# A change to a kernel

A Trainium2 kernel in raw Bass. Each change is traced through the code before it is run; then its result is given, and at the end why.

## The inputs

From the reference program:

~~~python
kernel_name = 'mk_gnn_preln_d4_gnn_r32_cd4fd2'
~~~

The reference program's inputs, by name, type and shape:

~~~text
x: float32 [3125, 64]
src: int32 [53125]
dst: int32 [53125]
edge_attr_64: float32 [53125, 64]
edge_weight: float32 [53125]
L1_gnn_W: float32 [64, 64]
L1_gnn_b: float32 [64]
L2_gnn_W_self: float32 [64, 64]
L2_gnn_W_neigh: float32 [64, 64]
L3_gnn_msg_W1: float32 [192, 128]
L3_gnn_msg_b1: float32 [128]
L3_gnn_msg_W2: float32 [128, 64]
L3_gnn_msg_b2: float32 [64]
L3_gnn_node_W1: float32 [128, 128]
L3_gnn_node_b1: float32 [128]
L3_gnn_node_W2: float32 [128, 64]
L3_gnn_node_b2: float32 [64]
L3_gnn_ln_scale: float32 [64]
L3_gnn_ln_offset: float32 [64]
~~~

## The kernel

This version passes the check below. Parts that the changes do not touch are left out, as marked.

~~~python
from contextlib import ExitStack
import concourse.bass as bass
from concourse import mybir
F32 = mybir.dt.float32
F16 = mybir.dt.float16
BF16 = mybir.dt.bfloat16
I32 = mybir.dt.int32
ALU = mybir.AluOpType
ACT = mybir.ActivationFunctionType
AX = mybir.AxisListType
N = 3125
E = 53125
D = 64
HID = 128
P = 128
NC = -(-N // P)
# ... lines 17 to 21 left out
G = 4
Q = 4
IT = T // (G * Q)
ROUNDS = -(-NC // 4)
# ... lines 26 to 34 left out
PC = NC * PW
PS = 8
# ... lines 37 to 42 left out
TK = T + KC
NOWHERE = 4000
NO_KEY = 512
GW = 42
RP = 3 * GW
SPAN = 4 * P
HIGH = -(-N // SPAN)
# ... lines 50 to 53 left out
SCALE = 1024.0
# ... lines 55 to 61 left out
IT1 = 12
NB = (T - IT1 * Q * G) // (2 * PS)
# ... lines 64 to 67 left out
SUMS1 = Q * IT1 + PS * NB
# ... lines 69 to 87 left out
GP = 125
PASS_DEG, PASS_L0, PASS_L1, PASS_L2, PASS_L3 = 0, 1, 4, 5, 6
NPASS = 7
def general_path(nc, sem, base_row, x, src, dst, edge_attr, edge_weight, w1, b1, w2s, w2n, mw1, mb1, mw2, mb2,
                 nw1, nb1, nw2, nb2, ln_scale, ln_offset, out):
    with ExitStack() as ctx:
        def sb(name, shape, dt=F32):
            return ctx.enter_context(nc.sbuf_tensor(name, shape, dt))
# ... lines 96 to 103 left out
        drel = sb("general_drel", [P, 4 * P])
        src_i = sb("general_src_i", [P, 4 * P], I32)
        wcol = sb("general_wcol", [P, 4 * P])
        ident = sb("general_ident", [P, P])
# ... lines 108 to 120 left out
        mb1_sb = sb("general_mb1_sb", [HID, 1])
        mw2_sb = sb("general_mw2_sb", [HID, D])
# ... lines 123 to 127 left out
        b1_bc = sb("general_b1_bc", [P, D])
# ... lines 129 to 139 left out
        deg = sb("general_deg", [GP, NC, 2])
# ... lines 141 to 157 left out
        hid_t = sb("general_hid_t", [HID, 2, G * P])
        msg = sb("general_msg", [P, 2, G, D])
        big = ctx.enter_context(nc.psum_tensor("general_big", [P, 4, 512], F32))
        seg = ctx.enter_context(nc.psum_tensor("general_seg", [P, 4, 512], F32))
        big_nodes = big[:, :, :].rearrange("p a b -> p (a b)")[0:GP, 0:NC * D].rearrange("p (c d) -> p c d", d=D)
        ld_edges, ld_x, ld_w = sem("ld_edges"), sem("ld_x"), sem("ld_w")
        fills = sem("fills")
        pads = sem("pads")
# ... lines 166 to 169 left out
        seg_done = [sem(f"seg_done{q}") for q in range(Q)]
# ... lines 171 to 177 left out
        hid_ready = [sem(f"hid_ready{r}") for r in range(2)]
        msg_done = [sem(f"msg_done{r}") for r in range(2)]
        msg_ready = [sem(f"msg_ready{r}") for r in range(2)]
        acc_step = sem("acc_step")
        dve_chain = sem("dve_chain")
        pool_chain = sem("pool_chain")
        acc_cleared = sem("acc_cleared")
# ... lines 185 to 188 left out
        ev = sem
# ... lines 190 to 350 left out
        def on_tensor(pe):
# ... lines 352 to 439 left out
            with pe.Fori(0, IT) as it:
                for s in range(Q + 3):
# ... lines 442 to 473 left out
                    if s >= 3:
                        q = s - 3
                        r, k = q % 2, it * 2 + q // 2
                        pe.wait_ge(msg_ready[r], 1 + k + 1)
                        pe.wait_ge(onehot_ready[q], n0 + it + 1)
                        pe.wait_ge(acc_step, Q * G - G + PASS_L3 * T + it * (Q * G) + q * G)
# ... lines 480 to 482 left out
                        op.then_inc(seg_done[q], 1)
            pe.wait_ge(acc_step, Q * G + NPASS * T)
# ... lines 485 to 499 left out
        def on_vector(dve):
            dve.sem_inc(acc_step, Q * G)
# ... lines 502 to 528 left out
            def edge_pass(n, weighted=False, acc=acc_t, rows=D, l3=False):
                with dve.Fori(0, IT) as it:
                    for q in range(Q):
                        base = it * (Q * G) + q * G
                        dve.wait_ge(seg_done[q], 1 + n * IT + it)
# ... lines 534 to 544 left out
                    for q in range(Q):
# ... lines 546 to 550 left out
                        dve.wait_ge(seg_done[q], 1 + n * IT + it + 1)
                        for j in range(G):
                            dve.wait_ge(acc_step, Q * G + n * T + base + j)
                            window = acc[:, bass.ds(nodes[j], W)]
                            dve.tensor_tensor(window, window, seg[0:rows, bank, j * W:(j + 1) * W], ALU.add).then_inc(acc_step, 1)
            dve.wait_ge(ld_edges, 9 * 16)
            dve.tensor_copy(src_t[:, :, :], raw_src[:, :, :]).then_inc(ev("src_t_ready"), 1)
            dve.tensor_tensor(drel_t[:, :, :], raw_dst[:, :, :], raw_dst[:, :, 0:1].broadcast_to([P, 4, P]), ALU.subtract).then_inc(ev("drel_t_ready"), 1)
            dve.wait_ge(ev("cols_ps"), 3)
            dve.tensor_copy(drel[:, :], big[:, 0, :]).then_inc(ev("edge_cols"), 1)
# ... lines 561 to 564 left out
            dve.tensor_copy(w2s_t[:, :], big[0:D, 3, 0:D]).then_inc(ev("w2_t"), 1)
            dve.tensor_copy(w2n_t[:, :], big[0:D, 3, D:2 * D]).then_inc(ev("w2_t"), 1)
            dve.wait_ge(ev("w2_t"), 2)
            dve.wait_ge(ld_x, 16)
            dve.wait_ge(fills, 7)
# ... lines 570 to 572 left out
            dve.wait_ge(ev("deg_ps"), 1)
# ... lines 574 to 610 left out
            for k in range(ROUNDS):
                chunks = min(4, NC - 4 * k)
                dve.wait_ge(ev("conv1_ps"), k + 1)
                dve.tensor_copy(h_t[:, 4 * k:4 * k + chunks, :],
                                seg[0:D, k % 4, 0:chunks * GP].rearrange("d (c p) -> d c p", p=GP)).then_inc(ev("conv1_t"), 1)
# ... lines 616 to 623 left out
            dve.sem_inc(ev("h_L2"), 1)
# ... lines 625 to 629 left out
            dve.wait_ge(ev("neigh_out"), 1)
# ... lines 631 to 647 left out
def dense_path(nc, sem, base_row, pair_row, x, src, dst, edge_attr, edge_weight, w1, b1, w2s, w2n, mw1, mb1, mw2, mb2,
               nw1, nb1, nw2, nb2, ln_scale, ln_offset, out):
    with ExitStack() as ctx:
        def sb(name, shape, dt=F32):
            return ctx.enter_context(nc.sbuf_tensor(name, shape, dt))
# ... lines 653 to 660 left out
        def carve(phase, n):
            at = carved[phase]
            carved[phase] = at + n
            assert at + n <= NC * AW // 2
            return a_words[:, at:at + n]
# ... lines 666 to 677 left out
        drel = sb("drel", [P, TK])
        src_i = sb("src_i", [P, TK], I32)
        wcol = sb("wcol", [P, TK])
        ident = sb("ident", [P, P])
# ... lines 682 to 685 left out
        iota_r = sb("iota_r", [P, PC], F16)
# ... lines 687 to 689 left out
        w2_t = sb("w2_t", [2 * D, D])
        b1_bc = sb("b1_bc", [P, D])
# ... lines 692 to 699 left out
        deg = sb("deg", [P, NC, 4])
# ... lines 701 to 717 left out
        nb = h_nb[:, :, 0:D]
# ... lines 719 to 735 left out
        assert keys_at // 2 + THR <= KEYS and N + GW <= NPAD <= KEYS and RP <= P
# ... lines 737 to 748 left out
        X = carve("l3", Q * G * 2 * D).rearrange("p (q j d) -> p q j d", q=Q, j=G)
        onehot3 = carve("l3", Q * G * GW).rearrange("p (q j w) -> p q j w", q=Q, j=G)
        onehot_t = carve("l3", Q * G * P // 2)[0:RP, :].bitcast(BF16).rearrange("p (q e) -> p q e", q=Q)
# ... lines 752 to 759 stand in the diff
        keys = carve("l3", NM * P // 2).bitcast(F16).rearrange("p (u e) -> p u e", u=NM)
        hot_low = carve("l3", NM * 2 * P).bitcast(F16).rearrange("p (u m e) -> p u m e", u=NM, m=4)
        chunk_of = carve("l3", NM * (HIGH + 1)).rearrange("p (u s) -> p u s", u=NM)[:, :, 0:HIGH]
        picked = carve("l3", HIGH * D).rearrange("p (s f) -> p s f", f=D)
        iota_4 = carve("l3", 4)
        y1_t = carve("l3", 4 * P)
        squares = carve("l3", D)
        mw1_se = carve("l3", HID)
# ... lines 768 to 775 stand in the diff
        nb2_bc = carve("l3", D)
        scale_bc = carve("l3", D)
        offset_bc = carve("l3", D)
# ... lines 779 to 806 left out
        big = ctx.enter_context(nc.psum_tensor("big", [P, 4, 512], F32))
        seg = ctx.enter_context(nc.psum_tensor("seg", [P, 4, 512], F32))
        big_nodes = big[:, :, :].rearrange("p a b -> p (a b)")[:, 0:NC * D].rearrange("p (c d) -> p c d", d=D)
        banks = [big[:, b, :] for b in range(4)] + [seg[:, b, :] for b in range(4)]
        ld_edges, ld_x, ld_w, ld_l3 = sem("dense_ld_edges"), sem("dense_ld_x"), sem("dense_ld_w"), sem("ld_l3")
        fills = sem("dense_fills")
        pads = sem("dense_pads")
# ... lines 814 to 821 left out
        seg_done = [sem(f"seg_done{q}") for q in range(Q)]
# ... lines 823 to 829 left out
        hid_ready = [sem(f"hid_ready{r}") for r in range(2)]
        msg_done = [sem(f"msg_done{r}") for r in range(2)]
        msg_ready = [sem(f"msg_ready{r}") for r in range(2)]
        acc_step = sem("acc_step")
# ... lines 834 to 838 left out
        ev = sem
# ... lines 840 to 857 left out
        def load_rows(eng, raw, flat):
            raw = raw.rearrange("p (c e) -> p c e", e=P)
            eng.dma_start(raw[:, 0:3, :], flat[0:3 * P * P].rearrange("(c p e) -> p c e", p=P, e=P)).then_inc(ld_edges, 16)
            eng.dma_start(raw[0:FULL - 3 * P, 3, :], flat[3 * P * P:FULL * P].rearrange("(p e) -> p e", e=P)).then_inc(ld_edges, 16)
            eng.dma_start(raw[FULL - 3 * P:T - 3 * P, 3, 0:TAIL], flat[FULL * P:E].rearrange("(p e) -> p e", p=1)).then_inc(ld_edges, 16)
        def load_edges(sp):
            sp.wait_ge(pads, 4)
            load_rows(sp, raw_dst, dst)
            load_rows(sp, raw_src, src)
            for c in range(4):
                groups = min(P // G, GROUPS - c * P // G)
                sp.dma_start(group_base[0:groups * G, c:c + 1],
                             bass.AP(dst.tensor, c * P * P, [[G * P, groups], [0, G], [1, 1]]),
                             allow_slow_non_contiguous=True).then_inc(ld_edges, 16)
            sp.dma_start(xs[:, 0:NC - 1, :], x[0:(NC - 1) * P, :].rearrange("(c p) d -> p c d", p=P)).then_inc(ld_x, 16)
            sp.wait_ge(ev("x_padded"), 1)
            sp.dma_start(xs[0:LASTN, NC - 1, :], x[(NC - 1) * P:N, :]).then_inc(ld_x, 16)
            for a, b in ((w1_sb[:, :], w1), (w2_cat[:, 0:D], w2n), (w2_cat[:, D:2 * D], w2s),
                         (b1_bc[:, :], b1.partition_broadcast(P))):
                sp.dma_start(a, b).then_inc(ld_w, 16)
        def early_done(eng):
            eng.wait_ge(ld_edges, 13 * 16)
            eng.wait_ge(bases_loaded, 8 * 16)
            eng.wait_ge(ld_x, 32)
            eng.wait_ge(ld_w, 16 * 4)
            eng.wait_ge(fills, FILLS)
        def load_bases(act):
            act.wait_ge(pads, 4)
# ... lines 886 to 895 left out
            act.wait_ge(fills, FILLS - 1)
            nc.scalar.copy(st_d[:, 0:1], ones[:, :]).then_inc(fills, 1)
        def on_sync(sp):
            for many, rows, flat in ((1, drel_16, drel_flat), (2, low_16, low_flat)):
                sp.wait_ge(ev("rows_16_ready"), many)
# ... lines 901 to 908 left out
            sp.wait_ge(ev("applied"), NB)
            sp.wait_ge(ev("spilled"), 16)
            for k in range(ROUNDS):
# ... lines 912 to 918 stand in the diff
            sp.dma_start(mw1_r, mw1[D:2 * D, :]).then_inc(ev("mw1_r_loaded"), 16)
            for a, b in ((mw1_se[0:D, :], mw1[0:D, :]), (mw1_se[D:2 * D, :], mw1[2 * D:3 * D, :]),
                         (mb1_sb, mb1.rearrange("(p a) -> p a", a=1)), (mw2_sb, mw2),
                         (nw1_ah[0:D, :], nw1[D:2 * D, :]), (nw1_ah[D:2 * D, :], nw1[0:D, :]),
# ... lines 923 to 929 stand in the diff
            def load_keys(m, tile, u):
                sp.wait_ge(senders_ready, m + 1)
                sp.dma_start(keys[:, u, :], low_flat[bass.ds(tile * P, P)].partition_broadcast(P)).then_inc(keys_loaded[u], 16)
# ... lines 933 to 936 left out
            def edge_loads(it, q, base, edges):
                sp.wait_ge(hid_done[q % 2], 1 + 2 * it + q // 2)
                if edges == G * P:
                    sp.dma_start(X[:, q, :, D:2 * D],
                                 edge_attr[bass.ds(base * P, G * P), :].rearrange("(j e) d -> e j d", e=P)).then_inc(edges_loaded[q], 16)
# ... lines 942 to 948 left out
                sp.dma_start(drel_bc[:, q, :], drel_flat[bass.ds(base * P, G * P)].partition_broadcast(RP)).then_inc(drel_loaded[q], 16)
            def node_loads(q, base):
                node = load_nodes(sp, base_row, base, 1, N - 1)[0]
                sp.dma_start(prw[:, q, :], pr_table[bass.ds(node, GW), :].rearrange("r (k h) -> (r k) h", k=3)).then_inc(prw_loaded[q], 16)
            sp.wait_ge(drel_stored, 64)
            sp.wait_ge(ev("x_cleared"), 1)
# ... lines 955 to 983 left out
        def pad_edges(pool):
            pool.memset(raw_dst[:, 3 * P:4 * P], NOWHERE).then_inc(pads, 1)
            pool.memset(raw_src[:, 3 * P:4 * P], 0).then_inc(pads, 1)
            pool.memset(raw_w[:, 3 * P:4 * P], 0.0).then_inc(pads, 1)
            pool.memset(group_base, 0)
            pool.memset(pair_base, 0)
            pool.memset(next_base, NOWHERE).then_inc(pads, 1)
            pool.memset(xs[:, NC - 1, :], 0.0).then_inc(ev("x_padded"), 1)
            pool.memset(ident[:, :], 0.0).then_inc(ev("ident_cleared"), 1)
            pool.wait_ge(ev("ident_cleared"), 1)
            pool.affine_select(out=ident[:, :], in_=ident[:, :], compare_op=ALU.not_equal, fill=1.0,
                               base=0, pattern=[[-1, P]], channel_multiplier=1).then_inc(fills, 1)
            for tile, pattern, per_partition in (
                    (starts, [[SUB, THR]], 0), (iota_p[:, :], [[1, 1]], 1), (iota_8[:, :, :], [[1, P], [0, 8]], 0),
                    (iota_43[:, :], [[1, 1]], 43), (iota_r[:, :], [[1, PC]], 0), (chunk_start[:, :], [[P, NC]], 0)):
                pool.iota(tile, pattern, base=0, channel_multiplier=per_partition,
                          allow_small_or_imprecise_dtypes=True).then_inc(fills, 1)
            pool.memset(ones[:, :], 1.0).then_inc(fills, 1)
            pool.memset(hot_l[:, 1, :, :], 0.0).then_inc(fills, 1)
        def on_gpsimd(pool):
# ... lines 1004 to 1008 left out
            def gathers(g, row, slot_free):
                pool.wait_ge(table_stored, 32 * (g + 1))
                with pool.Fori(0, (IT1, IT)[g]) as it:
                    for q in range(Q):
                        pool.wait_ge(idx_ready[q], g * IT1 + it + 1)
# ... lines 1014 to 1021 left out
            def rows_summed(it, q):
                pool.wait_ge(seg_done[q], 1 + it)
            def rows_transposed(it, q):
                pool.wait_ge(transposed[q % 2], 1 + 2 * it + q // 2)
            pool.wait_ge(ld_edges, 13 * 16)
# ... lines 1027 to 1050 left out
            def chunk_distance(c):
                firsts = load_nodes(pool, first_row, c * SUBS, SUBS, T)
                pool.wait_ge(hot_d_ready, c)
                for u in range(SUBS):
                    pool.tensor_tensor(rel[:, u * KS:(u + 1) * KS], dst_c[:, bass.ds(firsts[u], KS)],
                                       chunk_start[:, bass.ds(c, 1)].broadcast_to([P, KS]), ALU.subtract).then_inc(ev("rel_ready"), 1)
                pool.wait_ge(hot_d_used, c)
                for u in range(SUBS):
                    pool.tensor_copy(w_near[:, u * KS:(u + 1) * KS, :], w_parts[:, bass.ds(firsts[u], KS), :]).then_inc(ev("w_near_ready"), 1)
            chunk_distance(0)
# ... lines 1061 to 1070 stand in the diff
            peeled = NODES_LAG
            def one_step(it, s, first, last):
                for lag, f in stages:
                    if first <= s - lag < last:
                        f(it + (s - lag) // Q, (s - lag) % Q)
            for s in range(peeled * Q):
                one_step(0, s, 0, GROUPS)
            with eng.Fori(peeled, IT) as it:
                for s in range(Q):
                    one_step(it, s, -longest, Q)
            for s in range(longest):
                one_step(IT, s, -longest, 0)
                between(s)
        def nodes_done(it, q, at):
            return q == at and not (isinstance(it, int) and it < NODES_LAG)
        def copy_idx(it, q):
            nc.scalar.copy(idx[:, q, :], src_i[:, bass.ds(it * (Q * G) + q * G, G)]).then_inc(idx_ready[q], 1)
        def on_scalar(act):
            for free in x_t_ready + hid_ready + msg_ready:
                act.sem_inc(free, 1)
            act.sem_inc(window_kept, 4)
            act.wait_ge(ld_edges, 13 * 16)
            nc.scalar.copy(dst_t, raw_dst).then_inc(ev("dst_t_ready"), 1)
            act.wait_ge(ev("drel_t_ready"), 1)
            nc.scalar.copy(drel_16, drel_t).then_inc(ev("rows_16_ready"), 1)
# ... lines 1096 to 1098 left out
            act.wait_ge(ev("src_low_ready"), 1)
            nc.scalar.copy(low_16, src_low).then_inc(ev("rows_16_ready"), 1)
# ... lines 1101 to 1104 left out
            nc.scalar.copy(w2_t[:, :], banks[7][:, 0:D]).then_inc(ev("edge_cols"), 1)
# ... lines 1106 to 1108 left out
            def keep_windows(it, degrees):
                bases = load_nodes(act, pair_row, it * PS, PS, N - 1)
                for k in range(PS):
                    act.wait_ge(window_built, it * PS + (PS + 1 + k))
                    act.wait_ge(window_kept, it * PS + (k + 4))
                    nc.scalar.copy(A[:, :, bass.ds(bases[k], PW)],
                                   big[:, k % 4, 0:PC].rearrange("p (s d) -> p s d", d=PW)).then_inc(window_kept, 1)
                    if degrees and k == PS - 2:
                        act.wait_ge(hot_d_used, it)
                        nc.scalar.copy(deg[:, bass.ds(it - 1, 1), :], seg[:, 0:1, 0:4]).then_inc(ev("deg_kept"), 1)
# ... lines 1119 to 1123 left out
            def copy_turned2(k):
                n = min(4, NC - 4 * k) * P
                act.wait_ge(ev("h_ps_L2"), k + 1)
# ... lines 1127 to 1136 stand in the diff
                    act.wait_ge(ev("sums_ps"), n * ROUNDS + k + 1)
                    if n * ROUNDS + k >= 2:
                        act.wait_ge(ev("sums_nodes"), n * ROUNDS + k - 1)
                    nc.scalar.activation(sums_t[:, k % 2, 0:cols], seg[:, 2 + k % 2, 0:cols], ACT.Copy,
                                         scale=1.0 / SCALE).then_inc(ev("sums_t"), 1)
# ... lines 1142 to 1148 left out
            for k in range(ROUNDS):
                n = min(4, NC - 4 * k) * P
                act.wait_ge(ev("conv1_ps"), k + 1)
                nc.scalar.copy(acc_t[:, 4 * k * P:4 * k * P + n], seg[0:D, k % 2, 0:n]).then_inc(ev("conv1_t"), 1)
            def next_idx1(it, q):
                act.wait_ge(seg_done[q], 1 + it)
# ... lines 1155 to 1170 left out
            for q in range(Q):
                act.wait_ge(seg_done[q], 1 + IT1)
# ... lines 1173 to 1177 left out
            def copy_h(k):
                n = min(4, NC - 4 * k) * P
                act.wait_ge(ev("h_ps_L3"), k + 1)
                nc.scalar.copy(acc_mem[:, 4 * k * P:4 * k * P + n], seg[:, k % 4, 0:n]).then_inc(ev("h_t_L3"), 1)
# ... lines 1182 to 1192 left out
                copy_h(k)
            pr_high(3)
            for k in range(ROUNDS):
# ... lines 1196 to 1203 stand in the diff
                act.wait_ge(transposed[q % 2], 1 + 2 * it + q // 2)
                copy_idx(it, q)
            def copy_rows(it, q):
                r, k = q % 2, it * 2 + q // 2
                act.wait_ge(transposed[r], k + 3)
                act.wait_ge(hid_done[r], k + 2)
                nc.scalar.copy(x_t[:, r, :], big[:, r, :]).then_inc(x_t_ready[r], 1)
# ... lines 1211 to 1224 stand in the diff
            for free in seg_done + hid_done + msg_done:
                pe.sem_inc(free, 1)
            for free in hid_done:
# ... lines 1228 to 1232 left out
            pe.wait_ge(fills, FILLS)
            def turn_rows0(b, t, name):
                pe.wait_ge(ev(name + "_ready"), 1)
                for c in range(4):
                    op = nc.tensor.transpose(banks[b][:, c * P:(c + 1) * P], t[:, c * P:(c + 1) * P], ident[:, :])
# ... lines 1238 to 1251 left out
            pe.wait_ge(ld_w, 16 * 4)
            pe.wait_ge(ev("ranges_ready"), 1)
            nc.tensor.transpose(banks[7][:, 0:D], w2_cat[:, :], ident[0:D, 0:D]).then_inc(ev("w2_ps"), 1)
# ... lines 1255 to 1282 left out
            def turn2(k):
# ... lines 1284 to 1288 left out
                op.then_inc(ev("h_ps_L2"), 1)
# ... lines 1290 to 1295 left out
            def dense_sums(n):
# ... lines 1297 to 1300 left out
                def turn_round(k):
                    pe.wait_ge(ev("sums_t"), n * ROUNDS + k + 1)
                    if n == 3 and k >= 4:
                        pe.wait_ge(ev("rows2_read"), k - 3)
# ... lines 1305 to 1363 left out
            def apply_block(b, buf, q, early):
                if q == 0:
                    pe.wait_ge(window_kept, (b + ITB) * PS + (PS + 4))
                    pe.wait_ge(acc_step, sums_added((b + 1) * Q))
# ... lines 1368 to 1374 left out
            def group_sums(g):
# ... lines 1376 to 1378 left out
                if g >= 2:
                    pe.wait_ge(acc_step, sums_added(sum_step(g - 2) + ADD_LAG) + 1)
                for j in range(G):
                    op = nc.tensor.matmul(seg[0:D, q % 2, 0:GW], row1(q, j), onehot1[q][:, j, :],
                                          start=(j == 0), stop=(j == G - 1))
                op.then_inc(seg_done[q], 1)
# ... lines 1385 to 1391 left out
            for q in range(Q):
                apply_block(NB - 1, (NB - 1) % 2, q, False)
                if q == 1:
                    pe.wait_ge(acc_step, Q + SUMS1 - PS)
                    conv1_late(0, (9, 10, SIDE + 9, SIDE + 10, 11))
            pe.wait_ge(acc_step, Q + SUMS1)
            conv1_late(1, range(SIDE + 11, NC))
            dense_sums(3)
            for k in range(ROUNDS - 2, ROUNDS):
# ... lines 1401 to 1407 stand in the diff
                for k in ks:
                    if k >= 4:
                        pe.wait_ge(ev("h_t_L3"), k - 3)
                    for c in range(4 * k, min(4 * k + 4, NC)):
                        op = nc.tensor.transpose(seg[:, k % 4, (c % 4) * P:(c % 4 + 1) * P], h_nb[:, c, :], ident[:, :])
                    op.then_inc(ev("h_ps_L3"), 1)
                for k in ks:
# ... lines 1415 to 1417 left out
                    else:
                        pe.wait_ge(ev("rows2_read"), min(k + 4, ROUNDS - 1))
                    for c in range(4 * k, min(4 * k + 4, NC)):
# ... lines 1421 to 1427 stand in the diff
                u = MADE.index(q)
                pe.wait_ge(senders_ready, it * NM + (u + NM + 1))
                pe.wait_ge(rows_chosen, it * NM + (u + 1))
# ... lines 1431 to 1440 left out
            def node_hidden(it, q):
# ... lines 1442 to 1444 left out
                pe.wait_ge(acc_step, it * Q + (Q + SUMS1 - 2 * Q))
                pe.wait_ge(ev("node_weights_ready"), 1)
                nc.tensor.matmul(made[:, 0:P], nw1_ah, acc_mem[:, bass.ds(it * P - NODES_LAG * P, P)],
                                 start=True, stop=True).then_inc(ev("y1_ps"), 1)
            def turn_rows(it, q):
                r, k = q % 2, it * 2 + q // 2
                if q in MADE:
                    pe.wait_ge(gathered[q], it * (16 * G - 16) + (16 * G * IT1 + 16 * G - 16))
                    pe.wait_ge(rows_chosen, it * NM + (MADE.index(q) + 2))
                else:
                    pe.wait_ge(gathered[q], (it + (IT1 + 1)) * (16 * G))
                pe.wait_ge(edges_loaded[q], (it + 1) * 16)
                pe.wait_ge(x_t_ready[r], k + 1)
                for j in range(G):
                    op = nc.tensor.transpose(big[:, r, j * P:(j + 1) * P], X[:, q, j, :], ident[:, :])
                op.then_inc(transposed[r], 1)
            def hidden_sums(it, q):
                r, k = q % 2, it * 2 + q // 2
                pe.wait_ge(x_t_ready[r], k + 2)
                pe.wait_ge(hid_ready[r], k + 1)
                pe.wait_ge(onehot_t_ready[q], it + 1)
                pe.wait_ge(prw_loaded[q], (it + 1) * 16)
# ... lines 1467 to 1491 stand in the diff
            pe.wait_ge(ev("y1_ready"), last.start + 1)
            for c in range(4):
                op = nc.tensor.matmul(big[:, 0, c * D:(c + 1) * D], y1_t[:, c * P:(c + 1) * P], nw2_sb, start=True, stop=True)
            op.then_inc(ev("y1_used"), 1)
        def on_vector(dve):
            dve.sem_inc(acc_step, Q)
# ... lines 1498 to 1504 left out
            def per_feature(v):
                return v.rearrange("p (a d) -> p a d", a=1).broadcast_to([P, NC, D])
# ... lines 1507 to 1522 left out
            def weighted_hots1(it, q):
                dve.wait_ge(seg_done[q], it + 1)
                for j in range(G):
                    t = it * (Q * G) + (q * G + j)
                    op = dve.tensor_scalar(onehot1[q][:, j, :], iota_r[:, 0:GW], drel[:, bass.ds(t, 1)], wcol[:, bass.ds(t, 1)],
# ... lines 1528 to 1536 stand in the diff
                dve.wait_ge(seg_done[q], it + (2 + n * IT1))
                dve.wait_ge(acc_step, steps_done)
                window = acc_t[:, bass.ds(node, GW)]
                dve.tensor_tensor(window, window, sums, ALU.add).then_inc(acc_step, 1)
            def weighted_lanes(b, h):
                it = b + ITB
                tiles = bass.ds(b * (2 * PS) + (T1 + 8 * h), 8)
# ... lines 1544 to 1546 left out
                for m, part in enumerate((mantissa_hi, mantissa_lo)):
                    op = dve.tensor_tensor(hot_l1[:, h, m, :, :], lanes1,
                                           part[:, tiles].rearrange("p (a k) -> p a k", a=1).broadcast_to([P, P, 8]), ALU.mult)
                op.then_inc(lanes_ready, 1)
            def weighted_hots(b, q):
                it = b + ITB
                for k in (2 * q, 2 * q + 1):
                    dve.wait_ge(window_built, it * PS + (k + 5))
                    for j in range(2):
                        t = b * (2 * PS) + (T1 + 2 * k + j)
                        op = dve.tensor_scalar(hot_r1[:, 2 * (k % 4) + j, :], iota_r[:, :], key_r[:, bass.ds(t, 1)],
                                               scale1[:, bass.ds(t, 1)], ALU.is_equal, ALU.mult)
                    op.then_inc(hot_r_ready, 1)
            def add_pairs(b, buf, half, steps_done):
                nodes = load_nodes(dve, pair_row, b * PS + (T1 // 2 + 4 * half), 4, N - 1)
                dve.wait_ge(ev("applied"), b + 1)
                for i in range(4):
                    k = 4 * half + i
                    dve.wait_ge(acc_step, steps_done + i)
                    window = acc_t[:, bass.ds(nodes[i], PW)]
                    dve.tensor_tensor(window, window, seg[0:D, 2 + buf, k * PW:(k + 1) * PW], ALU.add).then_inc(acc_step, 1)
            def early_nodes(b, buf):
# ... lines 1569 to 1577 left out
                bias = b1_bc.rearrange("p (a d) -> p a d", a=1).broadcast_to([P, 2, D])
# ... lines 1579 to 1603 left out
            def senders(it, q):
# ... lines 1605 to 1617 left out
            def node_step(it, j, op):
                op.then_inc(ev("node_steps"), 1)
                dve.wait_ge(ev("node_steps"), it * NODE_STEPS + (j - NODES_LAG * NODE_STEPS))
            def node_norm(it, q):
# ... lines 1622 to 1624 left out
                node_step(it, 3, dve.tensor_reduce(st_c[:, bass.ds(it - NODES_LAG, 1)], squares, AX.X, ALU.add))
                node_step(it, 4, dve.tensor_tensor(node_of(nb, it), node_of(nb, it), one_node(scale_bc), ALU.mult))
                node_step(it, 5, dve.tensor_tensor(node_of(xs, it), node_of(xs, it), node_of(hs, it), ALU.add))
                node_step(it, 6, dve.tensor_tensor(node_of(xs, it), node_of(xs, it), one_node(offset_bc), ALU.add))
            def choose_rows(it, q):
# ... lines 1630 to 1634 left out
                dve.tensor_scalar(chunk_of[:, u, :], iota_r[:, 0:HIGH], src_high[:, bass.ds(t, 1)], None, ALU.is_equal).then_inc(ev("chunk_found"), 1)
                dve.wait_ge(ev("chunk_found"), m + 1)
                dve.wait_ge(rows_made, m + (NM + 1))
                dve.tensor_tensor(picked, made.rearrange("p (s f) -> p s f", f=D),
                                  chunk_of[:, u, :].rearrange("p (s a) -> p s a", a=1).broadcast_to([P, HIGH, D]), ALU.mult).then_inc(ev("picked"), 1)
                dve.wait_ge(ev("picked"), m + 1)
                dve.wait_ge(transposed[q % 2], 1 + 2 * it + q // 2)
                op = dve.tensor_reduce(X[:, q, 2, 0:D], picked.rearrange("p s f -> p f s"), AX.X, ALU.add)
                if nodes_done(it, q, 1):
                    op = node_step(it, 1, dve.tensor_tensor(node_of(nb, it), node_rows.rearrange("p (a d) -> p a d", a=1), one_node(nb2_bc), ALU.add))
                    dve.sem_inc(rows_chosen, 1)
# ... lines 1646 to 1656 stand in the diff
                dve.tensor_scalar(onehot_t[:, q, :], drel_bc[:, q, :], row_of[0:RP, 0:1], None, ALU.is_equal).then_inc(onehot_t_ready[q], 1)
            dve.wait_ge(ld_edges, 13 * 16)
            dve.wait_ge(bases_loaded, 8 * 16)
            dve.wait_ge(fills, FILLS)
            def rows_of(v):
                return v.rearrange("p (c e) -> p c e", e=P)
            def per_tile(v):
                return v.rearrange("p (c a) -> p c a", a=1).broadcast_to([P, 4, P])
# ... lines 1665 to 1671 left out
            dve.tensor_scalar(src_low, raw_src, SPAN - 1, None, ALU.bitwise_and).then_inc(ev("src_low_ready"), 1)
# ... lines 1673 to 1676 left out
            dve.wait_ge(ld_x, 32)
# ... lines 1678 to 1692 left out
            def window_hots(it, degrees):
                for h in range(2):
                    dve.wait_ge(window_built, it * PS + (5 + 4 * h))
                    same_as(hot_l[:, h, :, :], key_l[:, bass.ds(it * (2 * PS) + 8 * h, 8)], P, 8)
                    same_as(hot_b[:, h, :, :], key_b[:, bass.ds(it * PS + 4 * h, 4)], NC, 4).then_inc(lanes_ready, 1)
# ... lines 1698 to 1851 left out
            def third_norm(k):
                cols = slice(4 * k, min(4 * k + 4, NC))
                dve.wait_ge(ev("turn2_used"), k + 1)
                dve.tensor_tensor(xs[:, cols, :], xs[:, cols, :], round_rows(k)[:, 0:cols.stop - cols.start, :], ALU.add).then_inc(ev("rows2_read"), 1)
                dve.wait_ge(ev("rows2_read"), k + 1)
# ... lines 1857 to 1880 left out
            dve.sem_inc(ev("h_parts_ready"), 1)
            link(dve.tensor_scalar(src_high.bitcast(I32), src_i[:, 0:T], 9, None, ALU.logical_shift_right))
            link(dve.tensor_copy(src_high, src_high.bitcast(I32)))
            for k in range(ROUNDS + 1):
# ... lines 1885 to 1888 left out
                if k:
                    cols = slice(4 * k - 4, min(4 * k, NC))
                    dve.wait_ge(ev("pr_middle"), k)
# ... lines 1892 to 1898 stand in the diff
                invsqrt(st_b[:, cols], st_a[:, cols], st_d[:, cols])
            def scaled_out(part):
                cols = OUTS[part]
                link(dve.tensor_tensor(nb[:, cols, :], nb[:, cols, :], per_node(st_b)[:, cols, :], ALU.mult))
                dve.tensor_tensor(xs[:, cols, :], xs[:, cols, :], nb[:, cols, :], ALU.add).then_inc(ev("out_ready"), 1)
            def last_nodes(v):
                return v.rearrange("p (a d) -> p a d", a=1).broadcast_to([P, 4, D])
# ... lines 1906 to 1911 left out
                    link(dve.tensor_tensor(xs[:, cols, :], xs[:, cols, :], last_nodes(offset_bc), ALU.add))
            for weights, many in ((nw2_sb, HID), (nb2_bc, P)):
                link(dve.tensor_reduce(st_a[0:many, 0:1], weights, AX.X, ALU.add))
# ... lines 1915 to 1922 stand in the diff
            cols = OUTS[1]
            dve.wait_ge(ev("y1_used"), 1)
            link(dve.tensor_tensor(nb[:, cols, :], big[:, 0, 0:4 * D].rearrange("p (c d) -> p c d", d=D), last_nodes(nb2_bc), ALU.add))
            link(dve.tensor_tensor(cur[:, cols, :], nb[:, cols, :], nb[:, cols, :], ALU.mult))
            link(dve.tensor_reduce(st_c[:, cols], cur[:, cols, :], AX.X, ALU.add))
            link(dve.tensor_tensor(nb[:, cols, :], nb[:, cols, :], last_nodes(scale_bc), ALU.mult))
            last_norm(1)
            scaled_out(1)
# ... lines 1931 to 1938 stand in the diff
        sems = {}
        def sem(name):
            if name not in sems:
# ... lines 1942 to 1994 left out
        def _(dve):
# ... lines 1996 to 2010 left out
            dve.tensor_scalar(same[:, 0, T - 1:T], base_row[:, T1 - G:T1 - G + 1], PW - 0.5 - (SIDE * P - GW), None, ALU.add).then_inc(base_steps, 1)
            dve.wait_ge(base_steps, 12)
            dve.tensor_scalar(same[:, 0, :], same[:, 0, :], PW - 0.5, None, ALU.is_gt).then_inc(base_steps, 1)
            dve.tensor_scalar(same[:, 3, :], same[:, 3, :], GW - 0.5, None, ALU.is_gt).then_inc(base_steps, 1)
# ... lines 2015 to 2043 left out
~~~

## The check

Each version is built for the chip and then run in the instruction-level simulator with its race detector on. The run must end, and the outputs must be finite and agree with the reference within bounds. A version can fail by a data race, a semaphore race, a deadlock, NaN or inf, wrong values, a read of memory that it has not written, or a refusal by the build. The simulator fills memory that was never written with NaN and refuses most reads of bytes that still belong to an earlier tile.

## Change 1, to the kernel above

~~~diff
--- before.py
+++ after.py
@@ -752,8 +752,9 @@
         drel_bc = carve("l3", Q * G * P // 2)[0:RP, :].bitcast(F16).rearrange("p (q e) -> p q e", q=Q)
         prw = carve("l3", Q * HID // 2)[0:RP, :].bitcast(BF16).rearrange("p (q h) -> p q h", q=Q)
         x_t = carve("l3", 2 * G * P).rearrange("p (r e) -> p r e", r=2)
-        hid_t = carve("l3", 2 * G * P).rearrange("p (r e) -> p r e", r=2)
-        msg = carve("l3", Q * G * D).rearrange("p (q j d) -> p q j d", q=Q, j=G)
+        hid_t = carve("l3", Q * G * P).rearrange("p (q e) -> p q e", q=Q)
+        msg_t = carve("l3", G * P)
+        msg = carve("l3", Q * G * D).rearrange("p (h j r d) -> p h j r d", h=Q // 2, j=G, r=2)
         pr_parts = carve("l3", NC * 3 * HID // 2).bitcast(BF16).rearrange("p (c k h) -> p c k h", k=3, h=HID)
         pr_rest = carve("l3", NC * HID).rearrange("p (c h) -> p c h", h=HID)
         h_parts = carve("l3", NC * D).bitcast(F16).rearrange("p (k c f) -> p k c f", k=2, f=D)
@@ -768,8 +769,7 @@
         mw1_r = carve("l3", HID)[D:2 * D, :]
         mb1_sb = carve("l3", 1)
         mw2_sb = carve("l3", D)
-        mb2_bc = carve("l3", G * D)
-        mb2_below = carve("l3", G * D)
+        mb2_sb = carve("l3", 1)
         nw1_ah = carve("l3", HID)
         nb1_sb = carve("l3", 1)
         nw2_sb = carve("l3", D)
@@ -912,7 +912,6 @@
                 cols = slice(4 * k * P, min(4 * (k + 1) * P, WIDE))
                 sp.dma_start(A[:, SS:NC, cols], spill[:, :, cols]).then_inc(ev(f"reloaded{k}"), 16)
             sp.wait_ge(ev("parts_ready"), len(PIECES) + 2 * ROUNDS + 3)
-            sp.dma_start(b1_bc[:, :], mb2.partition_broadcast(P)).then_inc(ev("ld_b2"), 16)
             sp.wait_ge(table_ready, 3)
             sp.dma_start(table_nodes[:, HALVES[0], :], hs[:, HALVES[0], :]).then_inc(table_stored, 16)
             sp.wait_ge(ev("adjacency_over"), 1)
@@ -923,7 +922,7 @@
                          (nb1_sb, nb1.rearrange("(p a) -> p a", a=1)), (nw2_sb, nw2),
                          (nb2_bc, nb2.partition_broadcast(P)),
                          (scale_bc, ln_scale.partition_broadcast(P)), (offset_bc, ln_offset.partition_broadcast(P)),
-                         *((mb2_bc[:, j * D:(j + 1) * D], mb2.partition_broadcast(P)) for j in range(G))):
+                         *((mb2_sb[r * D:(r + 1) * D, :], mb2.rearrange("(p a) -> p a", a=1)) for r in range(2))):
                 sp.dma_start(a, b).then_inc(ld_l3, 16)
             sp.wait_ge(table_ready, 4)
             sp.dma_start(table_nodes[:, HALVES[1], :], hs[:, HALVES[1], :]).then_inc(table_stored, 16)
@@ -1061,10 +1060,17 @@
             with pool.Fori(1, NC) as c:
                 chunk_distance(c)
             gathers(0, row1, rows_summed)
+            def clear_sums(k):
+                pool.wait_ge(ev("h_ps_L2"), k + 1)
+                pool.memset(nb[:, 4 * k:min(4 * k + 4, NC), :], 0.0).then_inc(ev("sums_cleared"), 1)
+            for k in range(4):
+                clear_sums(k)
             pool.wait_ge(ev("adjacency_over"), 1)
             pool.memset(X[:, Q - 1, :, :], 0.0).then_inc(ev("x_cleared"), 1)
             pool.iota(iota_4, [[P, 4]], base=0, channel_multiplier=1, allow_small_or_imprecise_dtypes=True).then_inc(ev("chooser_ready"), 1)
             pool.wait_ge(ev("x_cleared"), 1)
+            for k in range(4, ROUNDS):
+                clear_sums(k)
             gathers(1, lambda q, j: X[:, q, j, 0:D], rows_transposed)
         def steps(eng, stages, between=lambda s: None):
             longest = max(lag for lag, _ in stages)
@@ -1127,10 +1133,6 @@
                 if k >= 2:
                     act.wait_ge(ev("turn2_used"), k - 1)
                 nc.scalar.copy(turn2_ring[:, k % 2, 0:n], seg[:, k % 2, 0:n]).then_inc(ev("h_t_L2"), 1)
-                act.wait_ge(ev("ld_b2"), 16)
-                for c in range(4 * k, min(4 * k + 4, NC)):
-                    op = nc.scalar.activation(nb[:, c, :], b1_bc[:, :], ACT.Copy, scale=deg[:, c, 0:1])
-                op.then_inc(ev("mb2_counted"), 1)
             def copy_sums(n):
                 for k in range(ROUNDS):
                     cols = min(4 * P, WIDE - 4 * k * P)
@@ -1196,8 +1198,7 @@
                 pr_middle(k)
                 if k + 4 < ROUNDS:
                     pr_high(k + 4)
-            act.wait_ge(ld_l3, 15 * 16)
-            nc.scalar.activation(mb2_below, mb2_bc, ACT.Copy, scale=-1.0).then_inc(ev("mb2_ready"), 1)
+            act.wait_ge(ld_l3, 13 * 16)
             def next_idx(it, q):
                 if isinstance(it, int) and it == 0:
                     return
@@ -1211,14 +1212,21 @@
             def hidden(it, q):
                 r, k = q % 2, it * 2 + q // 2
                 act.wait_ge(hid_done[r], k + 3)
-                act.wait_ge(msg_done[r], k + 1)
-                nc.scalar.activation(hid_t[:, r, :], big[:, 2 + r, :], ACT.Relu, bias=mb1_sb).then_inc(hid_ready[r], 1)
+                act.wait_ge(msg_done[0], k)
+                nc.scalar.activation(hid_t[:, q, :], big[:, 2 + r, :], ACT.Relu, bias=mb1_sb).then_inc(hid_ready[r], 1)
+            def message_relu(it, q):
+                if q % 2 == 0:
+                    return
+                k = it * 2 + q // 2
+                act.wait_ge(msg_done[0], k + 2)
+                act.wait_ge(msg_done[1], k + 1)
+                nc.scalar.activation(msg_t, seg[:, 2, :], ACT.Relu, bias=mb2_sb).then_inc(msg_ready[0], 1)
             def node_relu(it, q):
                 if not nodes_done(it, q, 0):
                     return
                 act.wait_ge(ev("y1_ps"), it + (1 - NODES_LAG))
                 nc.scalar.activation(y1_t[:, 0:P], made[:, 0:P], ACT.Relu, bias=nb1_sb).then_inc(ev("y1_ready"), 1)
-            steps(act, [(0, next_idx), (2, node_relu), (3, copy_rows), (4, hidden)])
+            steps(act, [(0, next_idx), (2, node_relu), (3, copy_rows), (4, hidden), (5, message_relu)])
             act.wait_ge(ev("y1_ps"), OUTS[1].start + 1)
             nc.scalar.activation(y1_t[:, :], seg[:, 0, 0:4 * P], ACT.Relu, bias=nb1_sb).then_inc(ev("y1_ready"), 1)
         def on_tensor(pe):
@@ -1401,7 +1409,7 @@
                 turn2(k)
             for k in range(ROUNDS - 2, ROUNDS):
                 weigh2(k)
-            pe.wait_ge(ev("mb2_counted"), ROUNDS)
+            pe.wait_ge(ev("sums_cleared"), ROUNDS)
             pe.wait_ge(ev("mw1_r_loaded"), 16)
             for half, ks in enumerate((range(0, 3), range(3, ROUNDS))):
                 pe.wait_ge(ev("h_L3"), half + 1)
@@ -1421,7 +1429,7 @@
                         op = nc.tensor.matmul(big[:, k % 4, (c % 4) * HID:(c % 4 + 1) * HID], h_t[:, c * P:(c + 1) * P], mw1_r, start=True, stop=True)
                     op.then_inc(ev("pr_ps"), 1)
             pe.wait_ge(ev("pr_copied"), ROUNDS)
-            pe.wait_ge(ld_l3, 15 * 16)
+            pe.wait_ge(ld_l3, 13 * 16)
             def make_rows(it, q):
                 if q not in MADE:
                     return
@@ -1467,25 +1475,40 @@
                 nc.tensor.matmul(big[:, 2 + r, :], mw1_se, x_t[:, r, :], start=True, stop=False)
                 nc.tensor.matmul(big[:, 2 + r, :], prw[:, q, :], onehot_t[:, q, :], start=False, stop=True).then_inc(hid_done[r], 1)
             def message_sums(it, q):
-                r, k = q % 2, it * 2 + q // 2
-                pe.wait_ge(hid_ready[r], k + 2)
-                pe.wait_ge(msg_ready[r], k + 1)
+                if q % 2 == 0:
+                    return
+                k = it * 2 + q // 2
+                pe.wait_ge(hid_ready[0], k + 2)
+                pe.wait_ge(hid_ready[1], k + 2)
+                pe.wait_ge(msg_ready[0], k + 1)
+                for r in range(2):
+                    op = nc.tensor.matmul(seg[r * D:(r + 1) * D, 2, :], mw2_sb, hid_t[:, q - 1 + r, :], start=True, stop=True)
+                op.then_inc(msg_done[0], 1)
+            def turn_messages(it, q):
+                if q % 2 == 0:
+                    return
+                k = it * 2 + q // 2
+                pe.wait_ge(msg_ready[0], k + 2)
+                pe.wait_ge(msg_ready[1], k + 1)
                 for j in range(G):
-                    op = nc.tensor.matmul(seg[:, 2 + r, j * D:(j + 1) * D], hid_t[:, r, j * P:(j + 1) * P],
-                                          mw2_sb, start=True, stop=True)
-                op.then_inc(msg_done[r], 1)
+                    op = nc.tensor.transpose(seg[:, 3, j * P:(j + 1) * P], msg_t[:, j * P:(j + 1) * P], ident[:, :])
+                op.then_inc(msg_done[1], 1)
             def window_sums(it, q):
-                r, k = q % 2, it * 2 + q // 2
-                pe.wait_ge(msg_ready[r], k + 2)
+                if q % 2 == 0:
+                    return
+                k, h = it * 2 + q // 2, q // 2
+                pe.wait_ge(msg_ready[1], k + 2)
                 pe.wait_ge(onehot_ready[q], it + (IT1 + 1))
                 pe.wait_ge(acc_step, it * Q + (Q + SUMS1 + q - 1))
                 for j in range(G):
-                    op = nc.tensor.matmul(seg[r * D:(r + 1) * D, 0, 0:GW], msg[:, q, j, :], onehot3[:, q, j, :],
-                                          start=(j == 0), stop=(j == G - 1))
-                op.then_inc(seg_done[q], 1)
+                    for r in range(2):
+                        op = nc.tensor.matmul(seg[r * D:(r + 1) * D, 0, h * GW:(h + 1) * GW], msg[:, h, j, r, :], onehot3[:, q - 1 + r, j, :],
+                                              start=(j == 0), stop=(j == G - 1))
+                        if j == G - 1:
+                            op.then_inc(seg_done[q - 1 + r], 1)
             pe.wait_ge(ev("h_parts_ready"), 1)
             pe.wait_ge(ev("chooser_ready"), 1)
-            steps(pe, [(0, make_rows), (1, turn_rows), (0, node_hidden), (2, hidden_sums), (3, message_sums), (5, window_sums)])
+            steps(pe, [(0, make_rows), (1, turn_rows), (0, node_hidden), (6, window_sums), (2, hidden_sums), (4, turn_messages), (3, message_sums)])
             pe.wait_ge(acc_step, Q + SUMS1 + GROUPS)
             last = OUTS[1]
             nc.tensor.matmul(seg[:, 0, 0:4 * P], nw1_ah, acc_mem[:, last.start * P:last.stop * P], start=True, stop=True).then_inc(ev("y1_ps"), 1)
@@ -1528,9 +1551,13 @@
                                            ALU.is_equal, ALU.mult)
                 op.then_inc(onehot_ready[q], 1)
             def plain_hots(it, q):
-                dve.wait_ge(seg_done[q], it + (1 + IT1))
-                dve.tensor_tensor(onehot3[:, q, :, :], iota_r[:, 0:GW].rearrange("p (a w) -> p a w", a=1).broadcast_to([P, G, GW]),
-                                  drel[:, bass.ds(it * (Q * G) + q * G, G)].rearrange("p (j a) -> p j a", a=1).broadcast_to([P, G, GW]),
+                if q % 2 == 0:
+                    return
+                for r in range(2):
+                    dve.wait_ge(seg_done[q - 1 + r], it + (1 + IT1))
+                dve.tensor_tensor(onehot3[:, q - 1:q + 1, :, :].rearrange("p q j w -> p (q j) w"),
+                                  iota_r[:, 0:GW].rearrange("p (a w) -> p a w", a=1).broadcast_to([P, 2 * G, GW]),
+                                  drel[:, bass.ds(it * (Q * G) + (q - 1) * G, 2 * G)].rearrange("p (j a) -> p j a", a=1).broadcast_to([P, 2 * G, GW]),
                                   ALU.is_equal).then_inc(onehot_ready[q], 1)
             def add_window(n, sums, it, q, steps_done):
                 node = load_nodes(dve, base_row, it * (Q * G) + q * G, 1, N - 1)[0]
@@ -1646,11 +1673,19 @@
                 else:
                     op.then_inc(rows_chosen, 1)
             def message(it, q):
-                r, k = q % 2, it * 2 + q // 2
-                dve.wait_ge(msg_done[r], k + 2)
+                if q % 2 == 0:
+                    return
+                k, h = it * 2 + q // 2, q // 2
+                dve.wait_ge(msg_done[1], k + 2)
+                dve.wait_ge(seg_done[q - 1], it + (1 + IT1))
                 dve.wait_ge(seg_done[q], it + (1 + IT1))
-                dve.tensor_tensor(msg[:, q, :, :], seg[:, 2 + r, 0:G * D].rearrange("p (j d) -> p j d", d=D),
-                                  mb2_below.rearrange("p (j d) -> p j d", d=D), ALU.max).then_inc(msg_ready[r], 1)
+                dve.tensor_copy(msg[:, h, :, :, :].rearrange("p j r d -> p (j r d)"), seg[:, 3, :]).then_inc(msg_ready[1], 1)
+            def add_windows(it, q):
+                if q % 2 == 0:
+                    return
+                h = q // 2
+                for r in range(2):
+                    add_window(1, seg[r * D:(r + 1) * D, 0, h * GW:(h + 1) * GW], it, q - 1 + r, it * Q + (Q + SUMS1 + q - 1 + r))
             def receivers(it, q):
                 dve.wait_ge(hid_done[q % 2], 1 + 2 * it + q // 2)
                 dve.wait_ge(drel_loaded[q], (it + 1) * 16)
@@ -1892,7 +1927,7 @@
                     link(dve.tensor_tensor(pr_parts[:, cols, 2, :], pr_rest[:, cols, :], pr_parts[:, cols, 1, :], ALU.subtract))
             dve.sem_inc(ev("pr_ready"), 1)
             dve.wait_ge(ev("chooser_ready"), 1)
-            dve.wait_ge(ev("mb2_ready"), 1)
+            dve.wait_ge(ld_l3, 13 * 16)
             def last_norm(part):
                 cols = OUTS[part]
                 link(dve.tensor_scalar(st_a[:, cols], st_c[:, cols], 1.0 / D, EPS, ALU.mult, ALU.add))
@@ -1915,8 +1950,8 @@
                 link(dve.tensor_scalar(st_c[0:many, 0:1], st_a[0:many, 0:1], 1.0 / D, None, ALU.mult))
                 link(dve.tensor_scalar(weights, weights, st_c[0:many, 0:1], None, ALU.subtract))
             dve.sem_inc(ev("node_weights_ready"), 1)
-            steps(dve, [(1, receivers), (4, message), (0, senders), (2, plain_hots), (0, node_norm),
-                        (7, lambda it, q: add_window(1, seg[q % 2 * D:(q % 2 + 1) * D, 0, 0:GW], it, q, it * Q + (Q + SUMS1 + q))),
+            steps(dve, [(1, receivers), (5, message), (0, senders), (4, plain_hots), (0, node_norm),
+                        (7, add_windows),
                         (0, choose_rows)],
                   between)
             scaled_out(0)
@@ -1931,8 +1966,8 @@
         return {'chunk_start': chunk_start, 'load_edges': load_edges, 'load_bases': load_bases, 'pad_edges': pad_edges, 'early_done': early_done, 'sync': on_sync, 'gpsimd': on_gpsimd, 'scalar': on_scalar, 'tensor': on_tensor, 'vector': on_vector}
 SHARED = {"sum_ps2": "early_steps", "ow_ready0": "pr_high", "ow_ready1": "pr_middle", "ow_ready2": "keys_loaded0", "ow_ready3": "keys_loaded1",
           "rstd_in": "senders_ready", "rstd_out": "rows_made", "self_out": "rows_chosen", "self_kept": "chunk_found",
-          "neigh_out": "h_parts_ready", "acc_cleared": "rows2_read", "deg_ps": "chooser_ready", "pads": "mb2_counted",
-          "w2_t": "mb2_ready", "sum_ps0": "node_weights_ready", "sum_ps1": "node_steps", "ld_w": "picked", "fills": "rows_16_ready", "h_L2": "src_low_ready", "ld_x": "x_cleared", "ld_edges": "ld_b2"}
+          "neigh_out": "h_parts_ready", "acc_cleared": "rows2_read", "deg_ps": "chooser_ready", "pads": "sums_cleared",
+          "sum_ps0": "node_weights_ready", "sum_ps1": "node_steps", "ld_w": "picked", "fills": "rows_16_ready", "h_L2": "src_low_ready", "ld_x": "x_cleared"}
 def build(nc, *args):
     dst = args[2]
     with ExitStack() as ctx:
~~~

### Trace

1. The diff in order.
 - Carve: `hid_t` grows to four slots, `msg_t` (512 words) is new, and `msg` becomes (h, j, r, d). The two `mb2` broadcasts become `mb2_sb` (1 word).
 - SP: the `b1_bc` reload of mb2 goes, and two `mb2_sb` loads replace four.
 - Pool: `clear_sums` zeroes `nb`.
 - ACT: `mb2_counted` and `mb2_below` go, `hidden` uses slot q, and `message_relu` is added.
 - PE: `message_sums` writes transposed messages to seg bank 2, `turn_messages` writes bank 3, `window_sums` works by pairs, and the stage lags change.
 - DVE: `plain_hots`, `message` and `add_windows` work by pairs, and the `mb2_ready` wait becomes `ld_l3`.
 - `SHARED`: names change.

2. Arithmetic. Before, max(m, -b) was summed and `nb` started at deg*b. Now `ACT.Relu, bias=mb2_sb` gives max(m+b, 0) and the sum starts at 0. These are the same value per edge. A padded edge has a zero one-hot row in both forms.

3. Layout. `seg[r*D:(r+1)*D, 2, :]` takes mw2_sb [128,64] stationary and hid_t [128,512] moving, so the output is [64,512] in one bank. Partition 64*r+d holds feature d of group q-1+r. The bias needs b[d] at partitions d and 64+d, and the two loads write exactly those halves. Transposing columns j*128.. gives `seg[e, 3, j*128 + r*64 + d]`. The copy flattens (j r d), so `msg[:, h, j, r, :]` is edge e of group q-1+r, tile j. It pairs with `onehot3[:, q-1+r, j, :]`. Size: 2*4*2*64 = 1024 words, matching the carve. The layout holds.

4. Space. The l3 carve grows by 1024 + 512 - 512 + 1 = 1025 words. With NC = 25 the printed pieces reach about 21,600 words if NM is 2. The definition of AW is left out, but `A[:, :, bass.ds(bases[k], PW)]` is indexed by bases up to N-1. If A has that width at 2 bytes, the limit is at least 25*3125/2, about 39,000 words. No shortage shows.

5. Load count. mw1_se 2, mb1, mw2, nw1_ah 2, nb1, nw2, nb2, scale and offset make 11; with two mb2 loads that is 13. All three waits now say `13 * 16`. DVE's replacement wait covers nw2_sb and nb2_bc, which it edits next. The removed `mb2_ready` also ordered ACT's copies before DVE; DVE's later accumulations reach ACT through `seg_done`, PE and `hid_ready`.

6. Does anything still wait on a removed name? `ld_b2`, `mb2_counted` and `mb2_ready` had their printed waits replaced or removed. In `SHARED` the general names `ld_edges` and `w2_t` lose only their aliases; `pads` now aliases `sums_cleared`. Dense uses `dense_pads`, so the counts do not mix.

7. Semaphores of the message chain, with pair index k = 2*it + q//2 and everything starting at 1.
 - `msg_done[0]` is k+2 after message_sums k. `hidden` waits for k, meaning pair k-2, which last read that slot of `hid_t`. For k = 0 and 1 it passes on the initial value.
 - `message_sums` waits for both `hid_ready` at k+2 (own data) and `msg_ready[0]` at k+1 (relu k-1 has read bank 2).
 - `message_relu` waits for `msg_done[0]` at k+2 and `msg_done[1]` at k+1 (transposes k-1 have read msg_t).
 - `turn_messages` waits for `msg_ready[0]` at k+2 and `msg_ready[1]` at k+1 (copy k-1 has read bank 3).
 - `message` waits for `msg_done[1]` at k+2 and both `seg_done` at it+1+IT1 (windows of it-1 have read msg[h]).

 At it=25, q=3: k=51, so the last values are 53 and agree. Each counter has one incrementing engine after the start.

8. One-hots. `plain_hots` writes both slots after both `seg_done` reach it+1+IT1, and increments only odd `onehot_ready`. PE waits only on odd q for it+IT1+1. Even counters are left idle. The slice covers 8 tiles, base (q-1)*G, which is right.

9. Window bank 0. Can PE write columns 42:84 while DVE reads 0:42 in the same quadrants? For q=3 PE waits for `it*Q + Q + SUMS1 + 2`, so windows 0 and 1 of this trip are added. For q=1 the count is it*Q + Q + SUMS1, so every earlier trip is added. No overlap is possible.

 Inside a pair, groups r=0 and r=1 are open together in bank 0, both with start. They occupy partitions 0-63 and 64-127. The Trainium skill's PSUM page says a first matmul clears the bits over the bank in the quadrants it writes, and that groups in different quadrants are independent. So r=1's start leaves r=0's bits set.

10. `add_windows` passes q-1+r and steps q-1+r. For q=1 those are steps 0 and 1, for q=3 steps 2 and 3; each add waits on the one before through `acc_step`. Operands are one PSUM and one SBUF input.

11. Deadlock, by engine steps for odd group g:
 - hidden_sums: PE g+2.
 - hidden: ACT g+4.
 - message_sums: PE g+3, last in its list.
 - message_relu: ACT g+5.
 - turn_messages: PE g+4.
 - message: DVE g+5.
 - window_sums: PE g+6.
 - add_windows: DVE g+7.

 ACT g+4 needs PE at most g+2: copy_rows(g+1) needs turn_rows at PE g+2, hidden(g) needs PE g+2. Hence PE g+3 can finish. In it, hidden_sums(g+1) needs copy_rows(g+1), which precedes hidden(g) on ACT.
 ACT g+5 needs PE at most g+3, and its copy_rows(g+2) precedes the relu, so PE g+4 finishes. There window_sums(g-2) needs message(g-2) at DVE g+3 and add_windows(g-4) at DVE g+3, whose data come from PE g+2.
 DVE g+3 ends with choose_rows(g+3), which needs make_rows at PE g+3. PE's turn_rows(g+3) is at g+4, so this closes. `node_hidden` at step 4it wants windows through (it-3, 3), added at DVE 4it-2. No cycle appears.

12. Tail and peel. PE's longest lag is now 6 and ACT's is 5. The tail runs every s-lag below 0, so all groups drain, and `acc_step` reaches Q+SUMS1+GROUPS.

13. `clear_sums`. Who last touches `nb` before the memset? The removed ACT write happened after `h_ps_L2 >= k+1`, and Pool waits on the same count. The body of turn2 is left out; nothing printed reads `nb` between it and the L3 transposes, since third_norm's printed lines touch xs. PE waits for `sums_cleared` at 7 = ROUNDS; Pool gives 4+3. Can Pool's wait block turn2? The only later Pool products shown are x_cleared, chooser_ready and gathers of pass 1, which feed SP edge loads and the L3 loops. Some turn2 prerequisites are left out, but none printed needs them.

14. First writes. msg_t, hid_t and msg are written before they are read. ACT writes them after the `ld_l3` wait, hence after the old adjacency use. Banks 2 and 3 were last read by ACT's copy_h, which precedes hidden and message_relu on ACT, and PE waits on those.

15. Forecast. No fault was found. The riskiest new access is window_sums writing the second column range of bank 0 with start set, closed by `pe.wait_ge(acc_step, it * Q + (Q + SUMS1 + q - 1))`. The remainder is the unseen turn2 and dense_sums lines. It should pass.

Verdict before the run: it passes the check (chance of passing: 83 in 100).

### Result

The version passed the check. It also gave the right result on a Trainium2 chip.

## Why change 1 passed

A near version failed with a data race:

~~~text
PsumBankConflict: PSUM bank conflict (core 0): PE WRITE(seg) and the earlier DVE READ(seg) both use PSUM bank 4, partitions 0-31, and nothing orders them: the earlier instruction is DVE instruction #1757 and engine PE is only synchronized with DVE instructions through #1756.
Prior Instruction I-11085 : DVE TensorTensor out=[dt.float32@acc_mem_set:R[DVE_tmp_11088][[3896, 64], [1, 42]]] in=[dt.float32@acc_mem_set:R[DVE_tmp_11088][[3896, 64], [1, 42]], dt.float32@seg_set:[[2048, 64], [1, 42]]] op=AluOpType.add  update:S[acc_step]++1
[cut]
~~~

From that version to this one:

~~~diff
--- before.py
+++ after.py
@@ -1500,5 +1500,5 @@
                 pe.wait_ge(msg_ready[1], k + 2)
                 pe.wait_ge(onehot_ready[q], it + (IT1 + 1))
-                pe.wait_ge(acc_step, it * Q + (Q + SUMS1 + q - 3))
+                pe.wait_ge(acc_step, it * Q + (Q + SUMS1 + q - 1))
                 for j in range(G):
                     for r in range(2):
~~~

The easiest place to break is seg bank 0. The change puts pair h's window sums in columns `h * GW:(h + 1) * GW`, so the PE can write one range while the DVE still reads the other. The columns differ, but bank and quadrants are the same. `pe.wait_ge(acc_step, it * Q + (Q + SUMS1 + q - 1))` prevents it. For q=1 the count covers every window of earlier trips; for q=3 it adds 2, windows 0 and 1 of this trip. Each `acc_step` increment of these windows sits on the DVE add that read the bank.

The near version waits with `q - 3`: for q=3 only earlier trips are covered, for q=1 the previous trip's last two adds are missing. The message fits: a DVE `TensorTensor` add reading 42 columns of seg, bank 4 (`big` holds four banks before it), which updates `acc_step`; the PE is ordered only through #1756 and the add is #1757. The PE instruction is not quoted; it is likely a `window_sums` matmul, the unordered add likely r=0 of the preceding pair.

The rule comes from the message and from the Trainium skill's PSUM page: two engines on one bank and quadrant must be ordered, even at disjoint columns.

The trace in hindsight. The forecast was right. Step 9 decided it: it asked whether the PE writes columns 42:84 while the DVE reads 0:42 and closed this with the very wait the near version loosens; its counts for q=1 and q=3 recompute. Step 14 has one false detail: it says that ACT writes `msg_t`, `hid_t` and `msg`, but `msg` is written by the DVE, in `dve.tensor_copy(msg[:, h, :, :, :]`; the DVE's own `dve.wait_ge(ld_l3, 13 * 16)` comes before it, so the conclusion stands. The 1025 words, the 13 loads, the slot waits up to 53 and the stage steps also recount. Step 4 rested on the left-out AW and a guessed NM. Step 13 rested on left-out lines of turn2 and dense_sums, step 14 on unprinted users of seg. The pass settles those for the simulator, and the right result on a Trainium2 chip shows no harm there. The trace named no fault.

To carry over. When window sums move to separate column ranges of one PSUM bank, check that the PE's wait still counts every vector-engine read of that bank in the same quadrants, not only reads of the columns being overwritten.
